# A change to a kernel

A Trainium2 kernel in raw Bass. Each change is traced through the code before it is run; then its result is given, and at the end why.

## The inputs

From the reference program:

~~~python
kernel_name = 'mk_adaln_ffn_d1_seqx_r8_79a960'
_drawn_inputs = setup_inputs
def setup_inputs(seed: int=0):
    np.random.seed(seed)
    _w = jnp.asarray
    def _rec_inputs():
        import jax
        import jax.numpy as jnp
        _rk = jax.random.key(seed)
        x = -7.109e-05 + 0.9999 * jax.random.normal(jax.random.fold_in(_rk, 1), (64, 32, 512), jnp.float32)
        _lenS = 32 - jax.random.randint(jax.random.fold_in(_rk, 7), (64,), 0, max(1, 32 // 4) + 1, jnp.int32)
        _lenS2 = 32 - jax.random.randint(jax.random.fold_in(_rk, 8), (64,), 0, max(1, 32 // 4) + 1, jnp.int32)
        itok_B_0_15 = jax.random.randint(jax.random.fold_in(_rk, 11), (64,), 0, 16, jnp.int32)
        return (x, itok_B_0_15)
    x, itok_B_0_15 = _rec_inputs()
    def _L0_cond_setup():
        import jax, jax.numpy as jnp
        import numpy as np
        NUM_CONDITIONS = 16
        IN_CH = 32
        OUT_CH = 32
        B = 64
        T = 512
        key = jax.random.key(seed)
        k_x, k_w, k_c = jax.random.split(key, 3)
        x = jax.random.normal(k_x, (B, IN_CH, T), dtype=jnp.float32)
        bound = float(np.sqrt(6.0 / IN_CH))
        weights = jax.random.uniform(k_w, (NUM_CONDITIONS, IN_CH, OUT_CH), dtype=jnp.float32, minval=-bound, maxval=bound)
        condition = jax.random.randint(k_c, (B,), 0, NUM_CONDITIONS, dtype=jnp.int64)
        return {'x': x, 'weights': weights, 'condition': condition}
    _L0_cond_all = _L0_cond_setup()
    _L0_cond_in = {k: v for k, v in _L0_cond_all.items() if k in ('weights',)}
    del _L0_cond_all
    def _L0_ffn_setup():
        import jax, jax.numpy as jnp
        import numpy as np
        N_EXPERTS = 28
        TOP_K = 2
        RANK = 8
        LORA_ALPHA = 16
        SCALING = LORA_ALPHA / RANK
        TEMP = 1.0
        key = jax.random.key(seed)
        ks = jax.random.split(key, 5)
        B, S, D_IN, D_OUT = (4, 256, 512, 512)
        x = jax.random.normal(ks[0], (B, S, D_IN), dtype=jnp.float32)
        base_W = jax.random.normal(ks[1], (D_OUT, D_IN), dtype=jnp.float32) * (1.0 / np.sqrt(D_IN))
        gate_W = jax.random.normal(ks[2], (N_EXPERTS, D_IN), dtype=jnp.float32) * (1.0 / np.sqrt(D_IN))
        lora_A = jax.random.normal(ks[3], (N_EXPERTS, RANK, D_IN), dtype=jnp.float32) * (1.0 / np.sqrt(D_IN))
        lora_B = jax.random.normal(ks[4], (N_EXPERTS, D_OUT, RANK), dtype=jnp.float32) * 0.01
        return {'x': x, 'base_W': base_W, 'gate_W': gate_W, 'lora_A': lora_A, 'lora_B': lora_B}
    _L0_ffn_all = _L0_ffn_setup()
    _L0_ffn_in = {k: v for k, v in _L0_ffn_all.items() if k in ('base_W', 'gate_W', 'lora_A', 'lora_B')}
    del _L0_ffn_all
    return {'x': x, 'itok_B_0_15': itok_B_0_15, 'L0_cond_weights': _L0_cond_in['weights'], 'L0_ffn_base_W': _L0_ffn_in['base_W'], 'L0_ffn_gate_W': _L0_ffn_in['gate_W'], 'L0_ffn_lora_A': _L0_ffn_in['lora_A'], 'L0_ffn_lora_B': _L0_ffn_in['lora_B']}
def setup_inputs(seed=0):
    import zlib
    import numpy as np
    out = dict(_drawn_inputs(seed))
    spreads = {}
    factors = {}
    for name, (base, spread) in spreads.items():
        noise = np.random.default_rng([zlib.crc32(name.encode()), seed]).standard_normal(out[name].shape)
        drawn = base * np.exp(spread * noise) if base else spread * noise
        out[name] = jnp.asarray(drawn.astype(out[name].dtype))
    for name, factor in factors.items():
        out[name] = (out[name] * factor).astype(out[name].dtype)
    return out
~~~

## The kernel

This version passes the check below.

~~~python
from contextlib import ExitStack
import concourse.bass as bass
from concourse import mybir
F32 = mybir.dt.float32
F32R = mybir.dt.float32r
I32 = mybir.dt.int32
U32 = mybir.dt.uint32
ALU = mybir.AluOpType
ACT = mybir.ActivationFunctionType
P = 128
TOP8 = 8
SCALING = 16 / 8
AHEAD = 4
def mixed_lora_ffn(nc, x, condition, mix_weights, base_wT, hl_wT, lora_b, out):
    ROWS, T = x.shape
    NUM_COND, C, _ = mix_weights.shape
    ER, D_OUT = lora_b.shape
    E = hl_wT.shape[1] - ER
    RANK = ER // E
    HL = ER + E
    BATCHES = P // C
    GROUPS = ROWS // P
    TC = T // P
    EC = 2
    EK = ER // EC
    XW = T + P
    assert GROUPS % 2 == 0 and T % P == 0 and EK <= P and HL <= 512 and D_OUT <= 512
    x_g = x.rearrange("(g p) t -> g p t", p=P)
    out_g = out.rearrange("(g p) t -> g p t", p=P)
    cond_g = condition.rearrange("(g b) -> g b", b=BATCHES)
    base_v = base_wT.rearrange("(k p) n -> p k n", p=P)
    hl_v = hl_wT.rearrange("(k p) n -> p k n", p=P)
    lora_b_v = lora_b.rearrange("(k p) n -> p k n", p=EK)
    with ExitStack() as ctx:
        def sb(name, shape, dt=F32):
            return ctx.enter_context(nc.sbuf_tensor(name, shape, dt))
        def ps(name, shape):
            return ctx.enter_context(nc.psum_tensor(name, shape, F32))
        def sem(name):
            return ctx.enter_context(nc.semaphore(name))
        xw = sb("xw", [P, GROUPS, XW])
        xw_hi = sb("xw_hi", [P, XW], F32R)
        xw_lo = sb("xw_lo", [P, XW], F32R)
        y_hi = sb("y_hi", [P, TC, P], F32R)
        y_lo = sb("y_lo", [P, TC, P], F32R)
        hl_w = sb("hl_w", [P, TC, HL])
        hl_w_hi = sb("hl_w_hi", [P, TC, HL], F32R)
        hl_w_lo = sb("hl_w_lo", [P, TC, HL], F32R)
        base_w = sb("base_w", [P, TC, D_OUT])
        base_w_hi = sb("base_w_hi", [P, TC, D_OUT], F32R)
        base_w_lo = sb("base_w_lo", [P, TC, D_OUT], F32R)
        lb = sb("lb", [P, EC, D_OUT])
        lb_hi = sb("lb_hi", [P, EC, D_OUT], F32R)
        lb_lo = sb("lb_lo", [P, EC, D_OUT], F32R)
        gated = sb("gated", [P, ER])
        gT_hi = sb("gT_hi", [P, EC, P], F32R)
        gT_lo = sb("gT_lo", [P, EC, P], F32R)
        ident = sb("ident", [P, P])
        expert_i = sb("expert_i", [P, E], I32)
        expert = sb("expert", [P, E])
        logit = sb("logit", [P, E])
        top = sb("top", [P, TOP8])
        top_at = sb("top_at", [P, TOP8], U32)
        top_atf = sb("top_atf", [P, 2])
        ratio = sb("ratio", [P, 1])
        halfsum = sb("halfsum", [P, 1])
        norm = sb("norm", [P, 1])
        second = sb("second", [P, E])
        gate = sb("gate", [P, E])
        result = sb("result", [P, 2, D_OUT])
        yT_ps = ps("yT_ps", [P, TC, P])
        hl_ps = ps("hl_ps", [P, 512])
        gT_ps = ps("gT_ps", [P, EC, 256])
        out_ps = [ps(f"out_ps{i}", [P, D_OUT]) for i in range(2)]
        h_ps = hl_ps[:, 0:ER].rearrange("p (e r) -> p e r", r=RANK)
        blocks_zeroed = sem("blocks_zeroed")
        group_loaded = [sem(f"group_loaded{i}") for i in range(2)]
        hl_w_loaded = sem("hl_w_loaded")
        base_w_loaded = [sem(f"base_w_loaded{k}") for k in range(TC)]
        lb_loaded = sem("lb_loaded")
        hl_w_hi_ready = sem("hl_w_hi_ready")
        hl_w_lo_ready = sem("hl_w_lo_ready")
        base_w_hi_ready = sem("base_w_hi_ready")
        base_w_lo_ready = sem("base_w_lo_ready")
        lb_hi_ready = sem("lb_hi_ready")
        lb_lo_ready = sem("lb_lo_ready")
        ident_zeroed = sem("ident_zeroed")
        ident_ready = sem("ident_ready")
        expert_i_ready = sem("expert_i_ready")
        expert_ready = sem("expert_ready")
        xw_hi_ready = sem("xw_hi_ready")
        xw_lo_ready = sem("xw_lo_ready")
        mixed = sem("mixed")
        y_hi_ready = sem("y_hi_ready")
        y_lo_ready = sem("y_lo_ready")
        hl_done = sem("hl_done")
        logit_ready = sem("logit_ready")
        top_ready = sem("top_ready")
        top_at_ready = sem("top_at_ready")
        top_atf_ready = sem("top_atf_ready")
        ratio_ready = sem("ratio_ready")
        halfsum_ready = sem("halfsum_ready")
        norm_ready = sem("norm_ready")
        second_ready = sem("second_ready")
        gate_ready = sem("gate_ready")
        gated_ready = sem("gated_ready")
        turned = sem("turned")
        gT_hi_ready = sem("gT_hi_ready")
        gT_lo_ready = sem("gT_lo_ready")
        out_done = sem("out_done")
        result_ready = sem("result_ready")
        stored = [sem(f"stored{i}") for i in range(2)]
        LOAD = 16 * (1 + BATCHES)
        PAIRS = (GROUPS - 2) // 2
        block = ctx.enter_context(nc.Block())
        @block.sync
        def _(sp):
            def load(half, odd):
                g = 2 * half + odd
                if not isinstance(half, int) or half > 0:
                    sp.wait_ge(group_loaded[odd], LOAD * half)
                sp.dma_start(xw[:, bass.ds(g, 1), 0:T].rearrange("p a t -> p (a t)"),
                             x_g[bass.ds(g, 1)].rearrange("a p t -> (a p) t")).then_inc(group_loaded[odd], 16)
                if isinstance(half, int) and g == 0:
                    sp.wait_ge(blocks_zeroed, 1)
                for b in range(BATCHES):
                    c = sp.value_load(cond_g[bass.ds(g, 1), b:b + 1], min_val=0, max_val=NUM_COND - 1)
                    sp.dma_start(xw[b * C:(b + 1) * C, bass.ds(g, 1), T + b * C:T + (b + 1) * C]
                                 .rearrange("p a d -> p (a d)"),
                                 mix_weights[bass.ds(c, 1)].rearrange("a c d -> (a c) d")
                                 ).then_inc(group_loaded[odd], 16)
            def store(half, odd):
                g = 2 * half + odd
                sp.wait_ge(result_ready, g + 1)
                sp.dma_start(out_g[bass.ds(g, 1)].rearrange("a p t -> (a p) t"),
                             result[:, odd, :]).then_inc(stored[odd], 16)
            for g in range(AHEAD):
                load(g // 2, g % 2)
            with sp.Fori(0, (GROUPS - AHEAD) // 2) as half:
                load(half + AHEAD // 2, 0)
                store(half, 0)
                load(half + AHEAD // 2, 1)
                store(half, 1)
            for g in range(GROUPS - AHEAD, GROUPS):
                store(g // 2, g % 2)
            for odd in range(2):
                sp.wait_ge(stored[odd], 16 * (GROUPS // 2))
        @block.gpsimd
        def _(pool):
            nc.gpsimd.memset(ident[:], 0.0).then_inc(ident_zeroed, 1)
            nc.gpsimd.iota(expert_i[:], pattern=[[1, E]], base=0, channel_multiplier=0).then_inc(expert_i_ready, 1)
            pool.wait_ge(ident_zeroed, 1)
            nc.gpsimd.affine_select(out=ident[:], in_=ident[:], compare_op=ALU.not_equal, fill=1.0, base=0,
                                    pattern=[[-1, P]], channel_multiplier=1).then_inc(ident_ready, 1)
            pool.wait_ge(expert_i_ready, 1)
            nc.gpsimd.tensor_copy(expert[:], expert_i[:]).then_inc(expert_ready, 1)
            def split_lo(g):
                pool.wait_ge(xw_hi_ready, g + 1)
                if not isinstance(g, int) or g > 0:
                    pool.wait_ge(mixed, g)
                nc.gpsimd.tensor_tensor(xw_lo[:], xw[:, bass.ds(g, 1), :].rearrange("p a t -> p (a t)"),
                                        xw_hi[:].bitcast(F32), ALU.subtract).then_inc(xw_lo_ready, 1)
            split_lo(0)
            with pool.Fori(1, GROUPS) as g:
                split_lo(g)
        @block.scalar
        def _(act):
            act.dma_start(hl_w[:], hl_v).then_inc(hl_w_loaded, 16)
            for k in range(TC):
                act.dma_start(base_w[:, k, :], base_v[:, k, :]).then_inc(base_w_loaded[k], 16)
            act.dma_start(lb[0:EK], lora_b_v).then_inc(lb_loaded, 16)
            def split_hi(half, odd):
                g = 2 * half + odd
                act.wait_ge(group_loaded[odd], LOAD * (half + 1))
                if not isinstance(g, int) or g > 0:
                    act.wait_ge(mixed, g)
                    act.wait_ge(xw_lo_ready, g)
                nc.scalar.copy(xw_hi[:], xw[:, bass.ds(g, 1), :].rearrange("p a t -> p (a t)")
                               ).then_inc(xw_hi_ready, 1)
            def mixed_hi(g):
                act.wait_ge(mixed, g + 1)
                if not isinstance(g, int) or g > 0:
                    act.wait_ge(y_lo_ready, g)
                nc.scalar.copy(y_hi[:], yT_ps[:]).then_inc(y_hi_ready, 1)
            def gate_ratio(g):
                act.wait_ge(top_ready, g + 1)
                if not isinstance(g, int) or g > 0:
                    act.wait_ge(gate_ready, g)
                    act.wait_ge(halfsum_ready, g)
                nc.scalar.activation(ratio[:], top[:, 0:1], ACT.Exp, bias=top[:, 1:2], scale=-1.0
                                     ).then_inc(ratio_ready, 1)
                act.wait_ge(top_at_ready, g + 1)
                nc.scalar.copy(top_atf[:], top_at[:, 0:2]).then_inc(top_atf_ready, 1)
            def turned_hi(g):
                act.wait_ge(turned, g + 1)
                if not isinstance(g, int) or g > 0:
                    act.wait_ge(out_done, g)
                    act.wait_ge(gT_lo_ready, g)
                nc.scalar.copy(gT_hi[0:EK], gT_ps[0:EK, :, 0:P]).then_inc(gT_hi_ready, 1)
            split_hi(0, 0)
            act.wait_ge(hl_w_loaded, 16)
            nc.scalar.copy(hl_w_hi[:], hl_w[:]).then_inc(hl_w_hi_ready, 1)
            mixed_hi(0)
            for k in range(TC):
                act.wait_ge(base_w_loaded[k], 16)
                nc.scalar.copy(base_w_hi[:, k, :], base_w[:, k, :]).then_inc(base_w_hi_ready, 1)
            split_hi(0, 1)
            gate_ratio(0)
            act.wait_ge(lb_loaded, 16)
            nc.scalar.copy(lb_hi[0:EK], lb[0:EK]).then_inc(lb_hi_ready, 1)
            mixed_hi(1)
            def pair(half):
                for odd in (0, 1):
                    g = 2 * half + 1 + odd
                    turned_hi(g - 1)
                    split_hi(half + 1, odd)
                    gate_ratio(g)
                    mixed_hi(g + 1)
            pair(0)
            with act.Fori(1, PAIRS) as half:
                pair(half)
            turned_hi(GROUPS - 2)
            gate_ratio(GROUPS - 1)
            turned_hi(GROUPS - 1)
        @block.vector
        def _(dve):
            nc.vector.memset(xw[:, :, T:XW], 0.0).then_inc(blocks_zeroed, 1)
            def mixed_lo(g):
                dve.wait_ge(y_hi_ready, g + 1)
                nc.vector.tensor_tensor(y_lo[:], yT_ps[:], y_hi[:].bitcast(F32), ALU.subtract
                                        ).then_inc(y_lo_ready, 1)
            def top_two(g):
                dve.wait_ge(hl_done, g + 1)
                nc.vector.tensor_copy(logit[:], hl_ps[:, ER:HL]).then_inc(logit_ready, 1)
                dve.wait_ge(expert_ready, 1)
                dve.wait_ge(logit_ready, g + 1)
                if not isinstance(g, int) or g > 0:
                    dve.wait_ge(ratio_ready, g)
                nc.vector.max(top[:], logit[:]).then_inc(top_ready, 1)
                dve.wait_ge(expert_ready, 1)
                dve.wait_ge(top_ready, g + 1)
                if not isinstance(g, int) or g > 0:
                    dve.wait_ge(top_atf_ready, g)
                nc.vector.max_index(top_at[:], top[:], logit[:]).then_inc(top_at_ready, 1)
            def gating(g):
                dve.wait_ge(ratio_ready, g + 1)
                nc.vector.tensor_scalar(halfsum[:], ratio[:], 1.0, 1.0 / SCALING, ALU.add, ALU.mult
                                        ).then_inc(halfsum_ready, 1)
                dve.wait_ge(top_atf_ready, g + 1)
                nc.vector.tensor_scalar(second[:], expert[:], top_atf[:, 1:2], ratio[:], ALU.is_equal, ALU.mult
                                        ).then_inc(second_ready, 1)
                dve.wait_ge(halfsum_ready, g + 1)
                nc.vector.reciprocal(norm[:], halfsum[:]).then_inc(norm_ready, 1)
                dve.wait_ge(second_ready, g + 1)
                nc.vector.scalar_tensor_tensor(gate[:], expert[:], top_atf[:, 0:1], second[:],
                                               ALU.is_equal, ALU.add).then_inc(gate_ready, 1)
                dve.wait_ge(norm_ready, g + 1)
                dve.wait_ge(gate_ready, g + 1)
                if not isinstance(g, int) or g > 0:
                    dve.wait_ge(turned, g)
                nc.vector.scalar_tensor_tensor(gated[:].rearrange("p (e r) -> p e r", r=RANK), h_ps, norm[:, 0:1],
                                               gate[:].unsqueeze(2).broadcast_to([P, E, RANK]),
                                               ALU.mult, ALU.mult).then_inc(gated_ready, 1)
            def turned_lo(g):
                dve.wait_ge(gT_hi_ready, g + 1)
                if not isinstance(g, int) or g > 0:
                    dve.wait_ge(out_done, g)
                nc.vector.tensor_tensor(gT_lo[0:EK], gT_ps[0:EK, :, 0:P], gT_hi[0:EK].bitcast(F32), ALU.subtract
                                        ).then_inc(gT_lo_ready, 1)
            def finish(half, odd):
                g = 2 * half + odd
                dve.wait_ge(out_done, g + 1)
                if not isinstance(half, int) or half > 0:
                    dve.wait_ge(stored[odd], 16 * half)
                nc.vector.tensor_tensor(result[:, odd, :], out_ps[odd][:],
                                        xw[:, bass.ds(g, 1), 0:T].rearrange("p a t -> p (a t)"), ALU.add
                                        ).then_inc(result_ready, 1)
            dve.wait_ge(hl_w_hi_ready, 1)
            nc.vector.tensor_tensor(hl_w_lo[:], hl_w[:], hl_w_hi[:].bitcast(F32), ALU.subtract
                                    ).then_inc(hl_w_lo_ready, 1)
            mixed_lo(0)
            for k in range(TC):
                dve.wait_ge(base_w_hi_ready, k + 1)
                nc.vector.tensor_tensor(base_w_lo[:, k, :], base_w[:, k, :], base_w_hi[:, k, :].bitcast(F32),
                                        ALU.subtract).then_inc(base_w_lo_ready, 1)
            top_two(0)
            gating(0)
            dve.wait_ge(lb_hi_ready, 1)
            nc.vector.tensor_tensor(lb_lo[0:EK], lb[0:EK], lb_hi[0:EK].bitcast(F32), ALU.subtract
                                    ).then_inc(lb_lo_ready, 1)
            mixed_lo(1)
            def pair(half):
                for odd in (0, 1):
                    g = 2 * half + 1 + odd
                    turned_lo(g - 1)
                    top_two(g)
                    gating(g)
                    mixed_lo(g + 1)
                    finish(half, odd)
            pair(0)
            with dve.Fori(1, PAIRS) as half:
                pair(half)
            turned_lo(GROUPS - 2)
            top_two(GROUPS - 1)
            gating(GROUPS - 1)
            turned_lo(GROUPS - 1)
            finish(GROUPS // 2 - 1, 0)
            finish(GROUPS // 2 - 1, 1)
        @block.tensor
        def _(pe):
            def three(dst, hi, lo, w_hi, w_lo, start, stop):
                nc.tensor.matmul(dst, hi, w_hi, start=start, stop=False)
                nc.tensor.matmul(dst, hi, w_lo, start=False, stop=False)
                return nc.tensor.matmul(dst, lo, w_hi, start=False, stop=stop)
            def mix(g):
                pe.wait_ge(xw_hi_ready, g + 1)
                pe.wait_ge(xw_lo_ready, g + 1)
                if not isinstance(g, int) or g > 0:
                    pe.wait_ge(y_hi_ready, g)
                    pe.wait_ge(y_lo_ready, g)
                for k in range(TC):
                    last = three(yT_ps[:, k, :], xw_hi[:, k * P:(k + 1) * P], xw_lo[:, k * P:(k + 1) * P],
                                 xw_hi[:, T:XW], xw_lo[:, T:XW], start=True, stop=True)
                last.then_inc(mixed, 1)
            def project(g):
                if isinstance(g, int) and g == 0:
                    pe.wait_ge(hl_w_hi_ready, 1)
                    pe.wait_ge(hl_w_lo_ready, 1)
                pe.wait_ge(y_hi_ready, g + 1)
                if not isinstance(g, int) or g > 0:
                    pe.wait_ge(gated_ready, g)
                for k in range(TC):
                    nc.tensor.matmul(hl_ps[:, 0:HL], y_hi[:, k, :], hl_w_hi[:, k, :], start=(k == 0), stop=False)
                    nc.tensor.matmul(hl_ps[:, 0:HL], y_hi[:, k, :], hl_w_lo[:, k, :], start=False, stop=False)
                pe.wait_ge(y_lo_ready, g + 1)
                for k in range(TC):
                    last = nc.tensor.matmul(hl_ps[:, 0:HL], y_lo[:, k, :], hl_w_hi[:, k, :], start=False,
                                            stop=(k == TC - 1))
                last.then_inc(hl_done, 1)
            def base(g, bank, k0, k1):
                if k0 == 0 and (not isinstance(g, int) or g > 1):
                    pe.wait_ge(result_ready, g - 1)
                for k in range(k0, k1):
                    if isinstance(g, int) and g == 0:
                        pe.wait_ge(base_w_hi_ready, k + 1)
                        pe.wait_ge(base_w_lo_ready, k + 1)
                    three(out_ps[bank][:], y_hi[:, k, :], y_lo[:, k, :], base_w_hi[:, k, :], base_w_lo[:, k, :],
                          start=(k == 0), stop=False)
            def turn(g):
                if isinstance(g, int) and g == 0:
                    pe.wait_ge(ident_ready, 1)
                pe.wait_ge(gated_ready, g + 1)
                if not isinstance(g, int) or g > 0:
                    pe.wait_ge(gT_hi_ready, g)
                    pe.wait_ge(gT_lo_ready, g)
                for h in range(EC):
                    last = nc.tensor.transpose(gT_ps[0:EK, h, 0:P], gated[:, h * EK:(h + 1) * EK], ident[:])
                last.then_inc(turned, 1)
            def lora(g, bank):
                if isinstance(g, int) and g == 0:
                    pe.wait_ge(lb_hi_ready, 1)
                    pe.wait_ge(lb_lo_ready, 1)
                pe.wait_ge(gT_hi_ready, g + 1)
                pe.wait_ge(gT_lo_ready, g + 1)
                for h in range(EC):
                    last = three(out_ps[bank][:], gT_hi[0:EK, h, :], gT_lo[0:EK, h, :], lb_hi[0:EK, h, :],
                                 lb_lo[0:EK, h, :], start=False, stop=(h == EC - 1))
                last.then_inc(out_done, 1)
            mix(0)
            project(0)
            base(0, 0, 0, TC)
            mix(1)
            def pair(half):
                for odd in (0, 1):
                    g = 2 * half + 1 + odd
                    turn(g - 1)
                    project(g)
                    base(g, 1 - odd, 0, TC)
                    mix(g + 1)
                    lora(g - 1, odd)
            pair(0)
            with pe.Fori(1, PAIRS) as half:
                pair(half)
            last_g = GROUPS - 1
            turn(last_g - 1)
            project(last_g)
            base(last_g, 1, 0, TC // 2)
            lora(last_g - 1, 0)
            turn(last_g)
            base(last_g, 1, TC // 2, TC)
            lora(last_g, 1)
def kernel(x, itok_B_0_15, L0_cond_weights, L0_ffn_base_W, L0_ffn_gate_W, L0_ffn_lora_A, L0_ffn_lora_B):
    import numpy as np
    import concourse.bacc as bacc
    from concourse.bass_utils import run_bass_kernel_spmd
    B, C, T = x.shape
    E, R, _ = L0_ffn_lora_A.shape
    D_OUT = L0_ffn_base_W.shape[0]
    lora_aT = np.asarray(L0_ffn_lora_A).reshape(E * R, T).T
    arrays = {
        "x": np.ascontiguousarray(np.asarray(x).reshape(B * C, T)),
        "condition": np.ascontiguousarray(itok_B_0_15),
        "mix_weights": np.ascontiguousarray(L0_cond_weights),
        "base_wT": np.ascontiguousarray(np.asarray(L0_ffn_base_W).T),
        "hl_wT": np.ascontiguousarray(np.concatenate([lora_aT, np.asarray(L0_ffn_gate_W).T], axis=1)),
        "lora_b": np.ascontiguousarray(np.asarray(L0_ffn_lora_B).transpose(0, 2, 1).reshape(E * R, D_OUT)),
    }
    nc = bacc.Bacc("TRN2", target_bir_lowering=False, num_devices=1)
    args = [nc.dram_tensor(name, a.shape, mybir.dt.from_np(a.dtype), kind="ExternalInput").ap()
            for name, a in arrays.items()]
    out = nc.dram_tensor("out", (B * C, D_OUT), F32, kind="ExternalOutput").ap()
    mixed_lora_ffn(nc, *args, out)
    r = run_bass_kernel_spmd(nc, [arrays], core_ids=[0])
    return r.results[0]["out"].reshape(B, C, D_OUT)
~~~

## The check

Each version is built for the chip and then run in the instruction-level simulator with its race detector on. The run must end, and the outputs must be finite and agree with the reference within bounds. A version can fail by a data race, a semaphore race, a deadlock, NaN or inf, wrong values, a read of memory that it has not written, or a refusal by the build. The simulator fills memory that was never written with NaN and refuses most reads of bytes that still belong to an earlier tile.

## Change 1, to the kernel above

~~~diff
--- before.py
+++ after.py
@@ -11,9 +11,9 @@
 TOP8 = 8
 SCALING = 16 / 8
 AHEAD = 4
-def mixed_lora_ffn(nc, x, condition, mix_weights, base_wT, hl_wT, lora_b, out):
+def mixed_lora_ffn(nc, x, row_condition, mix_weights, base_wT, hl_wT, lora_b, out):
     ROWS, T = x.shape
-    NUM_COND, C, _ = mix_weights.shape
+    C = mix_weights.shape[1]
     ER, D_OUT = lora_b.shape
     E = hl_wT.shape[1] - ER
     RANK = ER // E
@@ -23,11 +23,10 @@
     TC = T // P
     EC = 2
     EK = ER // EC
-    XW = T + P
     assert GROUPS % 2 == 0 and T % P == 0 and EK <= P and HL <= 512 and D_OUT <= 512
     x_g = x.rearrange("(g p) t -> g p t", p=P)
     out_g = out.rearrange("(g p) t -> g p t", p=P)
-    cond_g = condition.rearrange("(g b) -> g b", b=BATCHES)
+    mix_rows = mix_weights.rearrange("n c d -> (n c) d")
     base_v = base_wT.rearrange("(k p) n -> p k n", p=P)
     hl_v = hl_wT.rearrange("(k p) n -> p k n", p=P)
     lora_b_v = lora_b.rearrange("(k p) n -> p k n", p=EK)
@@ -38,9 +37,14 @@
             return ctx.enter_context(nc.psum_tensor(name, shape, F32))
         def sem(name):
             return ctx.enter_context(nc.semaphore(name))
-        xw = sb("xw", [P, GROUPS, XW])
-        xw_hi = sb("xw_hi", [P, XW], F32R)
-        xw_lo = sb("xw_lo", [P, XW], F32R)
+        x_all = sb("x_all", [P, GROUPS, T])
+        mix_all = sb("mix_all", [P, GROUPS, C])
+        x_now = sb("x_now", [P, T])
+        blocks = sb("blocks", [P, P])
+        row_cond = sb("row_cond", [P, GROUPS], I32)
+        row = sb("row", [P, GROUPS], I32)
+        channel = sb("channel", [P, GROUPS], I32)
+        mix_row = sb("mix_row", [P, GROUPS], U32)
         y_hi = sb("y_hi", [P, TC, P], F32R)
         y_lo = sb("y_lo", [P, TC, P], F32R)
         hl_w = sb("hl_w", [P, TC, HL])
@@ -74,7 +78,12 @@
         out_ps = [ps(f"out_ps{i}", [P, D_OUT]) for i in range(2)]
         h_ps = hl_ps[:, 0:ER].rearrange("p (e r) -> p e r", r=RANK)
         blocks_zeroed = sem("blocks_zeroed")
-        group_loaded = [sem(f"group_loaded{i}") for i in range(2)]
+        x_loaded = [sem(f"x_loaded{i}") for i in range(2)]
+        row_cond_loaded = sem("row_cond_loaded")
+        row_ready = sem("row_ready")
+        channel_ready = sem("channel_ready")
+        mix_row_ready = sem("mix_row_ready")
+        mix_gathered = [sem(f"mix_gathered{i}") for i in range(2)]
         hl_w_loaded = sem("hl_w_loaded")
         base_w_loaded = [sem(f"base_w_loaded{k}") for k in range(TC)]
         lb_loaded = sem("lb_loaded")
@@ -88,8 +97,8 @@
         ident_ready = sem("ident_ready")
         expert_i_ready = sem("expert_i_ready")
         expert_ready = sem("expert_ready")
-        xw_hi_ready = sem("xw_hi_ready")
-        xw_lo_ready = sem("xw_lo_ready")
+        x_staged = sem("x_staged")
+        blocks_placed = sem("blocks_placed")
         mixed = sem("mixed")
         y_hi_ready = sem("y_hi_ready")
         y_lo_ready = sem("y_lo_ready")
@@ -110,7 +119,6 @@
         out_done = sem("out_done")
         result_ready = sem("result_ready")
         stored = [sem(f"stored{i}") for i in range(2)]
-        LOAD = 16 * (1 + BATCHES)
         PAIRS = (GROUPS - 2) // 2
         block = ctx.enter_context(nc.Block())
         @block.sync
@@ -118,22 +126,15 @@
             def load(half, odd):
                 g = 2 * half + odd
                 if not isinstance(half, int) or half > 0:
-                    sp.wait_ge(group_loaded[odd], LOAD * half)
-                sp.dma_start(xw[:, bass.ds(g, 1), 0:T].rearrange("p a t -> p (a t)"),
-                             x_g[bass.ds(g, 1)].rearrange("a p t -> (a p) t")).then_inc(group_loaded[odd], 16)
-                if isinstance(half, int) and g == 0:
-                    sp.wait_ge(blocks_zeroed, 1)
-                for b in range(BATCHES):
-                    c = sp.value_load(cond_g[bass.ds(g, 1), b:b + 1], min_val=0, max_val=NUM_COND - 1)
-                    sp.dma_start(xw[b * C:(b + 1) * C, bass.ds(g, 1), T + b * C:T + (b + 1) * C]
-                                 .rearrange("p a d -> p (a d)"),
-                                 mix_weights[bass.ds(c, 1)].rearrange("a c d -> (a c) d")
-                                 ).then_inc(group_loaded[odd], 16)
+                    sp.wait_ge(x_loaded[odd], 16 * half)
+                sp.dma_start(x_all[:, bass.ds(g, 1), :].rearrange("p a t -> p (a t)"),
+                             x_g[bass.ds(g, 1)].rearrange("a p t -> (a p) t")).then_inc(x_loaded[odd], 16)
             def store(half, odd):
                 g = 2 * half + odd
                 sp.wait_ge(result_ready, g + 1)
                 sp.dma_start(out_g[bass.ds(g, 1)].rearrange("a p t -> (a p) t"),
                              result[:, odd, :]).then_inc(stored[odd], 16)
+            sp.dma_start(row_cond[:], row_condition).then_inc(row_cond_loaded, 16)
             for g in range(AHEAD):
                 load(g // 2, g % 2)
             with sp.Fori(0, (GROUPS - AHEAD) // 2) as half:
@@ -147,36 +148,45 @@
                 sp.wait_ge(stored[odd], 16 * (GROUPS // 2))
         @block.gpsimd
         def _(pool):
+            nc.gpsimd.iota(row[:], pattern=[[0, GROUPS]], base=0, channel_multiplier=1).then_inc(row_ready, 1)
+            nc.gpsimd.iota(expert_i[:], pattern=[[1, E]], base=0, channel_multiplier=0).then_inc(expert_i_ready, 1)
             nc.gpsimd.memset(ident[:], 0.0).then_inc(ident_zeroed, 1)
-            nc.gpsimd.iota(expert_i[:], pattern=[[1, E]], base=0, channel_multiplier=0).then_inc(expert_i_ready, 1)
-            pool.wait_ge(ident_zeroed, 1)
-            nc.gpsimd.affine_select(out=ident[:], in_=ident[:], compare_op=ALU.not_equal, fill=1.0, base=0,
-                                    pattern=[[-1, P]], channel_multiplier=1).then_inc(ident_ready, 1)
-            pool.wait_ge(expert_i_ready, 1)
-            nc.gpsimd.tensor_copy(expert[:], expert_i[:]).then_inc(expert_ready, 1)
-            def split_lo(g):
-                pool.wait_ge(xw_hi_ready, g + 1)
-                if not isinstance(g, int) or g > 0:
-                    pool.wait_ge(mixed, g)
-                nc.gpsimd.tensor_tensor(xw_lo[:], xw[:, bass.ds(g, 1), :].rearrange("p a t -> p (a t)"),
-                                        xw_hi[:].bitcast(F32), ALU.subtract).then_inc(xw_lo_ready, 1)
-            split_lo(0)
-            with pool.Fori(1, GROUPS) as g:
-                split_lo(g)
+            pool.wait_ge(mix_row_ready, 1)
+            for g in range(GROUPS):
+                if g >= 2:
+                    pool.wait_ge(mix_gathered[g % 2], 16 * (g // 2))
+                nc.gpsimd.indirect_dma_start(
+                    out=mix_all[:, g, :], out_offset=None, in_=mix_rows,
+                    in_offset=bass.IndirectOffsetOnAxis(ap=mix_row[:, g:g + 1], axis=0),
+                ).then_inc(mix_gathered[g % 2], 16)
+                if g == 1:
+                    pool.wait_ge(ident_zeroed, 1)
+                    nc.gpsimd.affine_select(out=ident[:], in_=ident[:], compare_op=ALU.not_equal, fill=1.0,
+                                            base=0, pattern=[[-1, P]], channel_multiplier=1
+                                            ).then_inc(ident_ready, 1)
+                    pool.wait_ge(expert_i_ready, 1)
+                    nc.gpsimd.tensor_copy(expert[:], expert_i[:]).then_inc(expert_ready, 1)
         @block.scalar
         def _(act):
             act.dma_start(hl_w[:], hl_v).then_inc(hl_w_loaded, 16)
             for k in range(TC):
                 act.dma_start(base_w[:, k, :], base_v[:, k, :]).then_inc(base_w_loaded[k], 16)
             act.dma_start(lb[0:EK], lora_b_v).then_inc(lb_loaded, 16)
-            def split_hi(half, odd):
+            def stage(half, odd):
                 g = 2 * half + odd
-                act.wait_ge(group_loaded[odd], LOAD * (half + 1))
+                act.wait_ge(x_loaded[odd], 16 * (half + 1))
                 if not isinstance(g, int) or g > 0:
                     act.wait_ge(mixed, g)
-                    act.wait_ge(xw_lo_ready, g)
-                nc.scalar.copy(xw_hi[:], xw[:, bass.ds(g, 1), :].rearrange("p a t -> p (a t)")
-                               ).then_inc(xw_hi_ready, 1)
+                nc.scalar.copy(x_now[:], x_all[:, bass.ds(g, 1), :].rearrange("p a t -> p (a t)")
+                               ).then_inc(x_staged, 1)
+                act.wait_ge(mix_gathered[odd], 16 * (half + 1))
+                if isinstance(g, int) and g == 0:
+                    act.wait_ge(blocks_zeroed, 1)
+                for b in range(BATCHES):
+                    last = nc.scalar.copy(
+                        blocks[b * C:(b + 1) * C, b * C:(b + 1) * C],
+                        mix_all[b * C:(b + 1) * C, bass.ds(g, 1), :].rearrange("p a d -> p (a d)"))
+                last.then_inc(blocks_placed, 1)
             def mixed_hi(g):
                 act.wait_ge(mixed, g + 1)
                 if not isinstance(g, int) or g > 0:
@@ -197,14 +207,14 @@
                     act.wait_ge(out_done, g)
                     act.wait_ge(gT_lo_ready, g)
                 nc.scalar.copy(gT_hi[0:EK], gT_ps[0:EK, :, 0:P]).then_inc(gT_hi_ready, 1)
-            split_hi(0, 0)
+            stage(0, 0)
             act.wait_ge(hl_w_loaded, 16)
             nc.scalar.copy(hl_w_hi[:], hl_w[:]).then_inc(hl_w_hi_ready, 1)
             mixed_hi(0)
             for k in range(TC):
                 act.wait_ge(base_w_loaded[k], 16)
                 nc.scalar.copy(base_w_hi[:, k, :], base_w[:, k, :]).then_inc(base_w_hi_ready, 1)
-            split_hi(0, 1)
+            stage(0, 1)
             gate_ratio(0)
             act.wait_ge(lb_loaded, 16)
             nc.scalar.copy(lb_hi[0:EK], lb[0:EK]).then_inc(lb_hi_ready, 1)
@@ -213,7 +223,7 @@
                 for odd in (0, 1):
                     g = 2 * half + 1 + odd
                     turned_hi(g - 1)
-                    split_hi(half + 1, odd)
+                    stage(half + 1, odd)
                     gate_ratio(g)
                     mixed_hi(g + 1)
             pair(0)
@@ -224,7 +234,13 @@
             turned_hi(GROUPS - 1)
         @block.vector
         def _(dve):
-            nc.vector.memset(xw[:, :, T:XW], 0.0).then_inc(blocks_zeroed, 1)
+            nc.vector.memset(blocks[:], 0.0).then_inc(blocks_zeroed, 1)
+            dve.wait_ge(row_ready, 1)
+            nc.vector.tensor_single_scalar(channel[:], row[:], C - 1, ALU.bitwise_and).then_inc(channel_ready, 1)
+            dve.wait_ge(channel_ready, 1)
+            dve.wait_ge(row_cond_loaded, 16)
+            nc.vector.scalar_tensor_tensor(mix_row[:], row_cond[:], float(C), channel[:], ALU.mult, ALU.add
+                                           ).then_inc(mix_row_ready, 1)
             def mixed_lo(g):
                 dve.wait_ge(y_hi_ready, g + 1)
                 nc.vector.tensor_tensor(y_lo[:], yT_ps[:], y_hi[:].bitcast(F32), ALU.subtract
@@ -273,7 +289,7 @@
                 if not isinstance(half, int) or half > 0:
                     dve.wait_ge(stored[odd], 16 * half)
                 nc.vector.tensor_tensor(result[:, odd, :], out_ps[odd][:],
-                                        xw[:, bass.ds(g, 1), 0:T].rearrange("p a t -> p (a t)"), ALU.add
+                                        x_all[:, bass.ds(g, 1), :].rearrange("p a t -> p (a t)"), ALU.add
                                         ).then_inc(result_ready, 1)
             dve.wait_ge(hl_w_hi_ready, 1)
             nc.vector.tensor_tensor(hl_w_lo[:], hl_w[:], hl_w_hi[:].bitcast(F32), ALU.subtract
@@ -313,14 +329,14 @@
                 nc.tensor.matmul(dst, hi, w_lo, start=False, stop=False)
                 return nc.tensor.matmul(dst, lo, w_hi, start=False, stop=stop)
             def mix(g):
-                pe.wait_ge(xw_hi_ready, g + 1)
-                pe.wait_ge(xw_lo_ready, g + 1)
+                pe.wait_ge(x_staged, g + 1)
+                pe.wait_ge(blocks_placed, g + 1)
                 if not isinstance(g, int) or g > 0:
                     pe.wait_ge(y_hi_ready, g)
                     pe.wait_ge(y_lo_ready, g)
                 for k in range(TC):
-                    last = three(yT_ps[:, k, :], xw_hi[:, k * P:(k + 1) * P], xw_lo[:, k * P:(k + 1) * P],
-                                 xw_hi[:, T:XW], xw_lo[:, T:XW], start=True, stop=True)
+                    last = nc.tensor.matmul(yT_ps[:, k, :], x_now[:, k * P:(k + 1) * P], blocks[:],
+                                            start=True, stop=True)
                 last.then_inc(mixed, 1)
             def project(g):
                 if isinstance(g, int) and g == 0:
@@ -399,7 +415,7 @@
     lora_aT = np.asarray(L0_ffn_lora_A).reshape(E * R, T).T
     arrays = {
         "x": np.ascontiguousarray(np.asarray(x).reshape(B * C, T)),
-        "condition": np.ascontiguousarray(itok_B_0_15),
+        "row_condition": np.ascontiguousarray(np.repeat(np.asarray(itok_B_0_15), C).reshape(-1, P).T),
         "mix_weights": np.ascontiguousarray(L0_cond_weights),
         "base_wT": np.ascontiguousarray(np.asarray(L0_ffn_base_W).T),
         "hl_wT": np.ascontiguousarray(np.concatenate([lora_aT, np.asarray(L0_ffn_gate_W).T], axis=1)),
~~~

### Trace

1. The hunks, in order.
- The signature takes `row_condition`; `NUM_COND`, `XW` and `cond_g` go; `mix_rows` is `(n c) d`.
- `xw`, `xw_hi`, `xw_lo` go; `x_all`, `mix_all`, `x_now`, `blocks`, `row_cond`, `row`, `channel`, `mix_row` come.
- `group_loaded`, `xw_hi_ready`, `xw_lo_ready`, `LOAD` go; `x_loaded[2]`, `row_cond_loaded`, `row_ready`, `channel_ready`, `mix_row_ready`, `mix_gathered[2]`, `x_staged`, `blocks_placed` come.
- SP loads only x, plus `row_cond` once.
- Pool: iotas, memset, 16 gathers, with ident and expert work after gather 1; `split_lo` goes.
- ACT: `stage` replaces `split_hi`.
- DVE: memset of `blocks`, then index arithmetic; `finish` reads `x_all`.
- PE: `mix` makes one fp32 matmul per k instead of three float32r ones.
- Host: `row_condition` is repeated, reshaped and transposed.

2. Sizes and leftover names. ROWS=2048, GROUPS=16, C=32, BATCHES=4, T=512, TC=4, PAIRS=7. Per partition `x_all` is 32 KiB and `mix_all` 2 KiB, replacing `xw` at 40 KiB; `x_now` plus `blocks` is 2.5 KiB against 5 KiB. Space shrinks. No printed line still uses `XW`, `NUM_COND`, `LOAD`, `cond_g` or `xw`. `three` remains in use by `base` and `lora`.

3. Are the gather indices right? The repeated vector has 2048 entries; reshaped it is [16,128], transposed [128,16], so `row_cond[p,g]` = condition[4g + p//32]. It fills `row_cond` [128,16] int32 exactly. `iota` with step 0 and channel multiplier 1 gives p; `bitwise_and` with 31 gives p mod 32. For p=37, g=3, condition 15: 15*32+5 = 485, and `mix_rows` has 512 rows. The maximum is 15*32+31 = 511, inside. The arithmetic passes through fp32 and stays far below 2^24, so conversion to U32 is exact.

4. Are those DVE operations ordered and legal? `row_ready` is waited before `row` is read, `channel_ready` and `row_cond_loaded` (16) before the multiply-add. The Trainium skill (VectorE scalar operands) warns that same-engine read-after-write needs a wait; `dve.wait_ge(channel_ready, 1)` supplies it. All operands are SBUF, 4-byte, starting at partition 0. The raw-bit immediate 31 is an integer passed to an integer bitwise op on int32, as required.

5. The gathers. `pool.wait_ge(mix_row_ready, 1)` precedes all of them, so the DMA reads complete indices. Each writes [128,32] into `mix_all[:, g, :]`, 128 contiguous bytes per partition, with indices from a [128,1] column. It is issued from Pool, the engine for indirect DMA. Row length 32 agrees on both sides. Destinations are distinct per g, so repeated source rows are harmless.

6. Can `mix_gathered` mix up increments from two DMAs? Parity 0: g=0 takes it to 16; g=2 waits 16 and takes it to 32; g=8 waits 64; g=14 waits 112 and takes it to 128. ACT waits `16 * (half + 1)`: 16 for g=0, 80 for g=8, 128 for g=14. A gather is issued only once its predecessor of that parity has its full count, so 16 cannot be made up of parts. The same walk on `x_loaded`: `load(half + AHEAD // 2, odd)` waits 16*(half+2), with 32 already demanded at g=4, before adding. That also holds.

7. `stage` against `mix`. For g=0 it waits `x_loaded[0]`≥16, copies 512 columns into `x_now`, waits the gather and `blocks_zeroed`, then copies four [32,32] blocks at partitions 0, 32, 64, 96. For g=1 it waits `mixed`≥1, so the matmuls of mix(0) have read both buffers. For g=9 it waits 9; for g=15, 15. Off-diagonal parts of `blocks` are zeroed once and never overwritten. Calls cover g=0,1 and half+1=1..7, which is 16 groups.

8. Only the last of four copies increments `blocks_placed`. Could an earlier copy still be landing? The Trainium skill (PSUM page) states that ScalarE's queue is strict FIFO and that an engine-attached update fires on completion. The earlier copies precede the increment on that FIFO and write disjoint bytes with no same-engine reader. The stale-read warning concerns a reader without a semaphore; here PE waits on `blocks_placed`, g+1. The remaining doubt is whether a predecessor's write is covered by its successor's completion, which FIFO execution of equal-sized copies supports.

9. The first readers. PE reads `x_now` after `x_staged` and `blocks` after `blocks_placed`, so every byte is written: 128×512 and 128×128. The matmul has fp32 on both operands, K=128, M=128, N=128. Output slices are 512 bytes within one 2 KiB bank. Each k uses `start=True, stop=True`; clearing written bits on k=1 leaves the k=0 data, and no slice accumulates later. `yT_ps` reuse waits `y_hi_ready` and `y_lo_ready`, unchanged.

10. The values: `x_now.T @ blocks` gives [t, row-out], with `blocks[32b+c, 32b+d]` = weights[cond][c][d], the same layout the old SP loads built. Full fp32 replaces a hi/lo sum, so precision does not drop.

11. Which waits went with removed code? ACT's `xw_lo_ready` guarded `xw_hi` from Pool's read; Pool no longer reads it. Pool's `mixed` wait guarded `xw_lo`, now gone. Does anything else lean on them? `y_hi` overwrite in `mixed_hi(g+1)` is behind `mixed`≥g+2, and PE issues `base(g)` before `mix(g+1)`. `y_lo` follows through `y_hi_ready`. `finish` reads `x_all` after `out_done`, which follows lora, mix and ACT's `x_loaded` wait. Those chains never passed through Pool.

12. Is there a cycle at startup? Pool issues its first iota without a wait, DVE computes indices from it and SP's first DMA, and Pool then gathers. `affine_select` waits `ident_zeroed`, and the in-place copy of `expert` waits `expert_i_ready`; neither needs anything from PE. Gather 2 waits only gather 0. DVE's `top_two(0)` wait on `expert_ready` needs just gathers 0 and 1 to be issued. PE's `turn(0)` waits `ident_ready`, likewise reachable. In the loop, ACT runs turned_hi(g-1), stage(g+1), gate_ratio(g), mixed_hi(g+1); PE runs turn(g-1), project, base, mix(g+1). Stage(g+1) needs `mixed`≥g+1, from mix(g), the previous trip. No circle.

13. Weighing: no fault was found. The riskiest new access is PE's read of `blocks`, with a single increment for four copies, closed by `last.then_inc(blocks_placed, 1)` on a FIFO engine and PE's wait for g+1. Second is the gather's acceptance of a U32 index column, whose values stay within 0..511. The forecast is that the version passes.

Verdict before the run: it passes the check (chance of passing: 86 in 100).

### Result

The version passed the check.

## Why change 1 passed

A near version failed with a data race:

~~~text
RaceCondition: Serialization hazard (Pool instruction with Q7 core 2 reading SBUF partitions 32-47 then Pool instruction with Q7 core 0 reading SBUF partitions 32-47): the earlier instruction completes at semaphore $108 >= 16 and engine Pool has only waited for $108 >= 0 when the current instruction issues; two Q7 cores both reading, or both writing, the same 16 SBUF partitions at the same time can corrupt data and hang the Pool engine (seen on trn2 hardware). Make the Pool engine wait for the earlier instruction's completion before it issues the current one.
Earlier instruction:
[cut]
~~~

From that version to this one (the hunks that bear on the fault; 5 others are left out):

~~~diff
--- before.py
+++ after.py
@@ -153,34 +153,18 @@
             nc.gpsimd.memset(ident[:], 0.0).then_inc(ident_zeroed, 1)
             pool.wait_ge(mix_row_ready, 1)
-            def gather(g):
+            for g in range(GROUPS):
+                if g >= 2:
+                    pool.wait_ge(mix_gathered[g % 2], 16 * (g // 2))
                 nc.gpsimd.indirect_dma_start(
                     out=mix_all[:, g, :], out_offset=None, in_=mix_rows,
                     in_offset=bass.IndirectOffsetOnAxis(ap=mix_row[:, g:g + 1], axis=0),
-                ).then_inc(mix_gathered[g], 16)
-            def place(g):
-                if isinstance(g, int) and g == 0:
-                    pool.wait_ge(blocks_zeroed, 1)
-                else:
-                    pool.wait_ge(mixed, g)
-                for b in range(BATCHES):
-                    last = nc.gpsimd.tensor_copy(
-                        blocks[b * C:(b + 1) * C, b * C:(b + 1) * C],
-                        mix_all[b * C:(b + 1) * C, bass.ds(g, 1), :].rearrange("p a d -> p (a d)"))
-                last.then_inc(blocks_placed, 1)
-            gather(0)
-            gather(1)
-            pool.wait_ge(mix_gathered[0], 16)
-            place(0)
-            pool.wait_ge(ident_zeroed, 1)
-            nc.gpsimd.affine_select(out=ident[:], in_=ident[:], compare_op=ALU.not_equal, fill=1.0, base=0,
-                                    pattern=[[-1, P]], channel_multiplier=1).then_inc(ident_ready, 1)
-            pool.wait_ge(expert_i_ready, 1)
-            nc.gpsimd.tensor_copy(expert[:], expert_i[:]).then_inc(expert_ready, 1)
-            for g in range(2, GROUPS):
-                gather(g)
-            for g in range(1, GROUPS):
-                pool.wait_ge(mix_gathered[g], 16)
-            with pool.Fori(1, GROUPS) as g:
-                place(g)
+                ).then_inc(mix_gathered[g % 2], 16)
+                if g == 1:
+                    pool.wait_ge(ident_zeroed, 1)
+                    nc.gpsimd.affine_select(out=ident[:], in_=ident[:], compare_op=ALU.not_equal, fill=1.0,
+                                            base=0, pattern=[[-1, P]], channel_multiplier=1
+                                            ).then_inc(ident_ready, 1)
+                    pool.wait_ge(expert_i_ready, 1)
+                    nc.gpsimd.tensor_copy(expert[:], expert_i[:]).then_inc(expert_ready, 1)
         @block.scalar
         def _(act):
@@ -196,4 +180,12 @@
                 nc.scalar.copy(x_now[:], x_all[:, bass.ds(g, 1), :].rearrange("p a t -> p (a t)")
                                ).then_inc(x_staged, 1)
+                act.wait_ge(mix_gathered[odd], 16 * (half + 1))
+                if isinstance(g, int) and g == 0:
+                    act.wait_ge(blocks_zeroed, 1)
+                for b in range(BATCHES):
+                    last = nc.scalar.copy(
+                        blocks[b * C:(b + 1) * C, b * C:(b + 1) * C],
+                        mix_all[b * C:(b + 1) * C, bass.ds(g, 1), :].rearrange("p a d -> p (a d)"))
+                last.then_inc(blocks_placed, 1)
             def mixed_hi(g):
                 act.wait_ge(mixed, g + 1)
~~~

The riskiest place is Pool running next to gathers in flight. Near version: `gather(0)`, `gather(1)`, `pool.wait_ge(mix_gathered[0], 16)`, then `place(0)` copied with `nc.gpsimd.tensor_copy(` at start partitions 0, 32, 64 and 96. Q7 cores count from the operand's start partition, so in the block starting at 32, core 0 reads 32-47. A 128-partition instruction from 0 reads them with core 2. The earlier instruction is likely `gather(1)`, reading `mix_row[:, g:g + 1]`: its semaphore completes at 16, and Pool had waited for none of it. The rule, from the message: two Q7 cores must not both read, or both write, the same 16 partitions without a completion wait.

Here the blocks are copied by `last = nc.scalar.copy(` on ACT, after `act.wait_ge(mix_gathered[odd], 16 * (half + 1))`. What Pool still issues after a gather, `affine_select` on `ident[:]`, the copy `expert[:], expert_i[:]` and other gathers, starts at partition 0 across 128, so each core keeps the same partitions. `pool.wait_ge(mix_gathered[g % 2], 16 * (g // 2))` separately keeps each parity's count whole. A chip run of this version: not run.

The trace in hindsight. The forecast was right, but no step tested the risk shown by the near version. Steps 5 and 6 checked the gathers' indices and counts, and step 12 the startup waits; none compared Q7 cores and start partitions of neighbouring Pool instructions. Steps 6 and 7 rightly closed the semaphore counts and the waits around the blocks' move to ACT; step 8 left a doubt open.

Step 12 is false in "the in-place copy of `expert`": the line is `nc.gpsimd.tensor_copy(expert[:], expert_i[:])`, two buffers; the in-place instruction is `affine_select` on `ident[:]`. Step 4 also cites the wrong place: the warning about a same-engine read-after-write stands in the VectorE page's section on the DRAIN, not in the text on scalar operands; the wait it asks for is there all the same.

The pass settles, for the check, step 8's doubt about one increment after four ACT copies and step 13's about the U32 index column. It leaves the chip open.

To carry over. When copies over partition slices are put on Pool beside an indirect DMA still in flight, count the Q7 cores from each operand's start partition and look for a completion wait wherever two different cores touch the same 16 partitions.
